# Language-model tower with recurrence, state-space and mixture-of-experts layers

A Trainium2 kernel in raw Bass, and a series of changes to it. Each change is traced through the code, then its result is given.

The kernel holds 2048 tokens as 16 tiles of 128 rows in `h` and runs them through a chain of layers, each engine following its own instruction stream. PE passes results to the other engines through four `BankQueue` objects of two PSUM banks each: a fill of key n waits for `emptied` at n - 1, a reader waits for `filled` at n + 1, and every key is meant to be counted once in `emptied`, in list order. In the first expert layer DVE adds a bias row into the eight-slot ring `y_of`, ACT squares each slot for its norm, Pool scales it into the ring `z_of`, and DVE adds the weighted result to `h`. In the second expert layer PE interleaves the shared experts (`y1`) with the routing: ranks of the chosen experts, then a slot list built from `pos_hot` (DVE) and `tile_hot` (Pool). Semaphores alone order the engines; DVE orders its own dependent steps with `link`, `settle` and `taken`.

## The inputs

The reference program's inputs, by name, type and shape:

~~~text
x: int32 [1, 2048]
L0_tok_conv_w: float32 [128, 8000, 3]
L0_attn_g: float32 [128]
L0_attn_W1: float32 [128, 128]
L0_attn_b1: float32 [128]
L0_attn_W2: float32 [128, 128]
L0_attn_b2: float32 [128]
L0_attn_dw_w: float32 [128, 128, 9]
L0_attn_dw_b: float32 [128]
L0_attn_pw_w: float32 [128, 128, 1]
L0_attn_pw_b: float32 [128]
L0_attn_Wi: float32 [128, 128]
L0_attn_bi: float32 [128]
L0_attn_Wr: float32 [128, 128]
L0_attn_br: float32 [128]
L0_attn_lam: float32 [128]
L0_attn_Wm1: float32 [128, 512]
L0_attn_bm1: float32 [512]
L0_attn_Wm2: float32 [512, 128]
L0_attn_bm2: float32 [128]
L0_ffn_Wg: float32 [128, 8]
L0_ffn_W1: float32 [8, 128, 128]
L0_ffn_b1: float32 [8, 128]
L0_ffn_W2: float32 [8, 128, 128]
L0_ffn_b2: float32 [8, 128]
L0_ffn_gamma: float32 [8, 128]
L0_ffn_beta: float32 [8, 128]
L1_attn_A: float32 [64, 64]
L1_attn_Bm: float32 [64, 128]
L1_attn_Cm: float32 [128, 64]
L1_attn_Dm: float32 [128, 128]
L1_attn_Wi: float32 [128, 128]
L1_attn_bi: float32 [128]
L1_attn_Wo: float32 [128, 128]
L1_attn_bo: float32 [128]
L1_attn_gamma: float32 [128]
L1_attn_beta: float32 [128]
L1_ffn_gate_w: float32 [16, 128]
L1_ffn_re_w1: float32 [16, 128, 512]
L1_ffn_re_b1: float32 [16, 512]
L1_ffn_re_w2: float32 [16, 512, 128]
L1_ffn_re_b2: float32 [16, 128]
L1_ffn_se_w1: float32 [2, 128, 512]
L1_ffn_se_b1: float32 [2, 512]
L1_ffn_se_w2: float32 [2, 512, 128]
L1_ffn_se_b2: float32 [2, 128]
~~~

## The kernel

This version passes the check below. Parts that the changes do not touch are left out, as marked.

~~~python
from contextlib import ExitStack
import concourse.bass as bass
from concourse import mybir
F32 = mybir.dt.float32
I32 = mybir.dt.int32
BF16 = mybir.dt.bfloat16
U32 = mybir.dt.uint32
ALU = mybir.AluOpType
ACT = mybir.ActivationFunctionType
AX = mybir.AxisListType
P = 128
T = 2048
NT = T // P
GT = 4
NG = NT // GT
GC = GT * P
TAPS0 = 3
K = 9
HALO = K // 2
MULT = 4
E0 = 8
E1 = 16
TOP1 = 4
SHARED = 2
ES = E1 + SHARED
FC = 4
NS = 64
LN_EPS = 1e-5
RMS_EPS = 1e-6
SQD = float(P) ** 0.5
SCAN_LEVELS = 7
POW_LEVELS = 4 + SCAN_LEVELS - 1
COLS = ["g", "b1", "b2", "dw_b", "pw_b", "bi", "br", "lam", "bm1_0", "bm1_1", "bm1_2", "bm1_3",
        "gamma", "beta"] + [f"moe_b1_{e}" for e in range(E0)]
ROW_BM2, ROW_BI, ROW_BO, ROW_B2, ROW_GAMMA = 0, 1, 2, 3, 3 + E0
ROWS = 3 + 2 * E0
FH = FC * P
XRING = 8
NACC = 4
RT = -(-(T * TOP1 // P + E1 - 1) // XRING) * XRING
LEAD = 3
GLEAD = 5
R_COMB = P
RW = P + E1
class BankQueue:
    def __init__(self, nc, ctx, name, banks, keys):
        self.banks = banks
        self.at = {key: n for n, key in enumerate(keys)}
        assert len(self.at) == len(keys)
        self.filled = ctx.enter_context(nc.semaphore(f"{name}_filled"))
        self.emptied = ctx.enter_context(nc.semaphore(f"{name}_emptied"))
        self.issued = 0
    def fill(self, pe, key):
        n = self.at[key]
        assert n == self.issued, (key, n, self.issued)
        self.issued += 1
        if n >= 2:
            pe.wait_ge(self.emptied, n - 1)
        return self.banks[n % 2]
    def full(self, eng, key):
        n = self.at[key]
        eng.wait_ge(self.filled, n + 1)
        return self.banks[n % 2]
    def taken(self, eng, key):
        eng.wait_ge(self.emptied, self.at[key] + 1)
def lm_tower_kernel(nc, ids, table, consts, cols, rows, attn_w, dw_w, wm1, wm2, moe_wg, moe_w1, moe_w2,
                    moe_beta, ssm_a, ssm_bT, ssm_c, ssm_d, ssm_wiT, ssm_woT, gate_wT, ffn_w1, ffn_w2, ffn_b1, ffn_b2,
                    consts_bf, slot_consts, rows_dram, sums_dram, out):
    with ExitStack() as ctx:
        def sb(name, shape, dt=F32):
            return ctx.enter_context(nc.sbuf_tensor(f"sb_{name}", shape, dt))
        def sem(name):
            return ctx.enter_context(nc.semaphore(name))
# ... lines 74 to 101 left out
        def column(name):
            n = COLS.index(name)
            return col[:, n:n + 1]
        def spread_row(at, n=1):
            return row[:, at * P:(at + n) * P]
        tok = sb("tok", [P, NT + 2], I32)
# ... lines 108 to 174 left out
        pst = ctx.enter_context(nc.psum_tensor("pst", [P, 8, GC], F32))
        bank = [pst[:, b, :] for b in range(8)]
        G, I = range(NG), range(NT)
        tr = BankQueue(nc, ctx, "transposed", bank[0:2],
                       [("xT_a", g) for g in G] + [("xT_b", g) for g in G] + [("xT_c", g) for g in G]
                       + [("combT0", g) for g in G] + [("xT_d", g) for g in G] + [("uT", g) for g in G]
                       + [("xT_e", g) for g in G] + [("list",)] + [("combT1", g) for g in G])
        ma = BankQueue(nc, ctx, "for_act", bank[2:4],
                       [("l2", g) for g in G] + [(w, c) for c in G for w in ("r", "i")]
                       + [("hid0", g, e) for g in G for e in range(E0)]
                       + [("hid1", g, e, f) for g in G for e in range(SHARED) for f in range(FC)])
        mv_keys = [("woC",), ("woD",)]
        for i in range(NT):
            mv_keys += [("q", i)] + ([("pow", i)] if i < POW_LEVELS else [])
        mv_keys += [("l1", g) for g in G] + [(w, c) for c in G for w in ("z", "lx")]
        mv_keys += [("wm1", g, m) for g in G for m in range(MULT)]
        mv_keys += [("state", i) for i in I] + [("carry", k) for k in range(SCAN_LEVELS)]
        mq = BankQueue(nc, ctx, "for_dve", bank[4:6], mv_keys)
        tm_keys = [("pT", g) for g in G] + [("out0", g) for g in G] + [("logit0", g) for g in G]
        tm_keys += [("beta0", g) for g in G] + [("y0", i, half) for i in I for half in range(2)]
        tm_keys += [("hm", g) for g in G] + [("y_ssm", g) for g in G] + [("logit1", g) for g in G]
        tm_keys += [("y1", 0), ("rank",), ("y1", 1), ("y1", 2), ("y1", 3)]
        tm_keys += [("b2", g) for g in G]
        tm = BankQueue(nc, ctx, "token_major", bank[6:8], tm_keys)
        ld_const = sem("ld_const")
        ld_ids = sem("ld_ids")
        ld_ssm = sem("ld_ssm")
        ld_attn = sem("ld_attn")
        ld_moe = sem("ld_moe")
        ld_rows = sem("ld_rows")
        ld_shared = sem("ld_shared")
        ld_w1 = sem("ld_w1")
        ld_w2 = sem("ld_w2")
# ... lines 208 to 240 left out
        x1_ready = sem("x1_ready")
        ssq_ready = sem("ssq_ready")
        base_ready = sem("base_ready")
        gelu_ready = sem("gelu_ready")
        hid_ready = sem("hid_ready")
        centered = sem("centered")
        exp0_ready = sem("exp0_ready")
        gate0_dve = sem("gate0_dve")
        comb0_ready = sem("comb0_ready")
        sq0_ready = sem("sq0_ready")
        sd0_ready = sem("sd0_ready")
        v0_ready = sem("v0_ready")
        moe_ready = sem("moe_ready")
        hb_ready = sem("hb_ready")
        h2_base = sem("h2_base")
        exp1_dve = sem("exp1_dve")
        exp1_act = sem("exp1_act")
        comb1_ready = sem("comb1_ready")
        acc_ready = sem("acc_ready")
        out_done = sem("out_done")
        X_A, X_B, X_C, X_D, X_U, X_E = (NG * n for n in range(6))
        V_A, V_C, V_D, V_U, V_E = (NG * n for n in range(5))
# ... lines 263 to 265 left out
        YR = 8
        def y_of(n):
            return early[:, 0:2, :].rearrange("p a (n c) -> p (a n) c", c=GC)[:, n % YR, :]
        def z_of(n):
            return early[:, 2:4, :].rearrange("p a (n c) -> p (a n) c", c=GC)[:, n % YR, :]
# ... lines 271 to 273 left out
        def routed_steps(eng, step, lead=LEAD):
            full = (RT - GLEAD - 1) // XRING
            for u in range(-lead, XRING):
                step(u, 0)
            with eng.Fori(1, full) as k:
                for u in range(XRING):
                    step(u, k)
            for u in range(XRING * full, RT):
                step(u, 0)
        block = ctx.enter_context(nc.Block())
        @block.sync
        def _(sp):
# ... lines 286 to 301 left out
            for dst, src in ((b1T, ffn_b1), (tri, consts_bf[:, 0:P]), (ones, consts_bf[:, P:2 * P])):
                sp.dma_start(dst[:], src).then_inc(ld_shared, 16)
            sp.wait_ge(blank_ready, 1)
            sp.wait_ge(x_ready, NG)
            sp.dma_start(rows_dram[T:T + P, :], blank[:]).then_inc(blank_stored, 16)
            for a in range(NACC):
                sp.dma_start(sums_dram[a].rearrange("(n p) c -> p n c", p=P),
                             blank[:, 0:P].unsqueeze(1).to_broadcast([P, NT + 1, P])).then_inc(blank_stored, 16)
            sp.wait_ge(tm.filled, tm.at[("y0", NT - 1, 1)] + 1)
            sp.dma_start(w_sh1[:], ffn_w1[:, E1:ES, :]).then_inc(ld_shared, 16)
            sp.dma_start(w_sh2[:], ffn_w2[:, E1:ES, :]).then_inc(ld_shared, 16)
            sp.dma_start(w_e2_all[:], ffn_w2[:, 0:E1, :].rearrange("p e f -> p (e f)")).then_inc(ld_w2, 16)
            sp.wait_ge(moe_ready, NT)
# ... lines 315 to 328 left out
        def _(pool):
            steps = [0]
            def link(ins):
                steps[0] += 1
                ins.then_inc(pool_step, 1)
                pool.wait_ge(pool_step, steps[0])
            nc.gpsimd.memset(blank[:], 0.0).then_inc(blank_ready, 1)
            link(nc.gpsimd.memset(gathered[:, NT + 1, :], 0.0))
            pool.wait_ge(ld_ids, 16)
            for j in range(NT + 2):
                n = P - 1 if j == NT + 1 else P
                g = max(0, min((j - 2) // GT, NG - 1))
                pool.indirect_dma_start(
                    out=gathered[0:n, j, :], out_offset=None, in_=table,
                    in_offset=bass.IndirectOffsetOnAxis(ap=tok[0:n, j:j + 1], axis=0)).then_inc(emb[g], 16)
            pool.wait_ge(ld_rows, 16)
            for g in G:
                s = slice(g * GT, (g + 1) * GT)
                pool.wait_ge(x1_ready, g + 1)
                link(nc.gpsimd.tensor_tensor(h[:, s, :], h[:, s, :], skip[:, s, :], ALU.add))
                nc.gpsimd.tensor_tensor(
                    h[:, s, :], h[:, s, :],
                    spread_row(ROW_BM2).unsqueeze(1).to_broadcast([P, GT, P]), ALU.add).then_inc(base_ready, 1)
            for n in range(2 * NT):
                tm.taken(pool, ("y0", n // 2, n % 2))
                if n >= YR:
                    pool.wait_ge(moe_ready, (n - YR) // 2 + 1)
                nc.gpsimd.tensor_tensor(z_of(n), y_of(n), spread_row(ROW_GAMMA + 4 * (n % 2), 4),
                                        ALU.mult).then_inc(v0_ready, 1)
            for g in G:
                s = slice(g * GT, (g + 1) * GT)
                pool.wait_ge(x_ready, X_D + g + 1)
                nc.gpsimd.tensor_tensor(
                    h[:, s, :], h[:, s, :],
                    spread_row(ROW_BO).unsqueeze(1).to_broadcast([P, GT, P]), ALU.add).then_inc(h2_base, 1)
            pool.wait_ge(pos_ready, 1)
            for i in I:
                if i >= 4:
                    pool.wait_ge(list_done, i - 3)
                for k in range(TOP1):
                    ins = nc.gpsimd.tensor_scalar(tile_hot[:, i % 4, k, :], tile_no, stile[:, k, i:i + 1],
                                                  id1[:, i:i + 1], ALU.is_equal, ALU.mult)
                ins.then_inc(tile_hot_ready, 1)
            pool.wait_ge(rows_stored, 16)
            pool.wait_ge(blank_stored, 16 * (1 + NACC))
            def gather_rows(n, k):
                pool.wait_ge(ids_ready, n + 1 + k * XRING)
                if n >= XRING or not isinstance(k, int):
                    pool.wait_ge(ry_emptied, n + 1 - XRING + k * XRING)
                pool.sem_inc(dma_started, 1)
                pool.indirect_dma_start(
                    out=xin[:, n % XRING, :], out_offset=None, in_=rows_dram,
                    in_offset=bass.IndirectOffsetOnAxis(ap=ids_in[:, n % XRING:n % XRING + 1], axis=0)
                    ).then_inc(gathered_in[n % XRING], 16)
            def add_rows(n, k):
                a = n % NACC
                pool.wait_ge(ry_emptied, n + 1 + k * XRING)
                if n >= NACC or not isinstance(k, int):
                    pool.wait_ge(summed[a], 16 * (n // NACC + k * (XRING // NACC)))
                pool.sem_inc(dma_started, 1)
                pool.indirect_dma_start(
                    out=sums_dram[a],
                    out_offset=bass.IndirectOffsetOnAxis(ap=ids_in[:, n % XRING:n % XRING + 1], axis=0),
                    in_=yout[:, a, :], in_offset=None, compute_op=ALU.add).then_inc(summed[a], 16)
            def step(s, k):
                if s + GLEAD < RT and s + GLEAD >= 0:
                    gather_rows(s + GLEAD, k)
                if s >= 0:
                    add_rows(s, k)
            routed_steps(pool, step, GLEAD)
        @block.scalar
        def _(act):
            def root(first, g):
                s = slice(g * GT, (g + 1) * GT)
                act.wait_ge(var_ready, first + g + 1)
                if first == V_A:
                    nc.scalar.activation(nrm[:, s], mv[:, s, 1], ACT.Sqrt, scale=float(P))
                nc.scalar.activation(std[:, s], mv[:, s, 1], ACT.Sqrt, bias=eps_ln).then_inc(std_ready, 1)
            def take_xT(key, g, scale=None, bias=None):
                src = tr.full(act, (key, g))
                dst = xT[:, g * GC:(g + 1) * GC]
                if scale is None:
                    nc.scalar.copy(dst, src).then_inc(tr.emptied, 1)
                elif bias is None:
                    nc.scalar.activation(dst, src, ACT.Copy, scale=scale).then_inc(tr.emptied, 1)
                else:
                    nc.scalar.activation(dst, src, ACT.Identity, scale=scale, bias=bias).then_inc(tr.emptied, 1)
            eps_ln = LN_EPS
            act.wait_ge(ld_const, 64)
# ... lines 418 to 425 left out
            for g in G:
                src = ma.full(act, ("l2", g))
                nc.scalar.activation(gl[:, g * GC:(g + 1) * GC], src, ACT.Gelu,
                                     bias=column("b2")).then_inc(ma.emptied, 1)
            for c in G:
                for key, dst, b in (("r", rg, "br"), ("i", ig, "bi")):
                    src = ma.full(act, (key, c))
                    nc.scalar.activation(dst[:, c * GC:(c + 1) * GC], src, ACT.Sigmoid,
                                         bias=column(b)).then_inc(ma.emptied, 1)
            ma.taken(act, ("i", NG - 1))
            act.wait_ge(lam_dve, 4)
            nc.scalar.activation(ra[:], rg[:], ACT.Exp, scale=lamv[:, 8:9]).then_inc(decay_ready, 1)
            nc.scalar.activation(rb[:], rg[:], ACT.Exp, scale=lamv[:, 9:10]).then_inc(decay_ready, 1)
            act.wait_ge(decay_ready, 2)
            nc.scalar.activation(rb[:], rb[:], ACT.Sqrt, scale=-1.0, bias=1.0).then_inc(decay_ready, 1)
            for g in G:
                act.wait_ge(x1_ready, g + 1)
# ... lines 443 to 451 left out
            for g in G:
                for m in range(MULT):
# ... lines 454 to 457 left out
                    nc.scalar.activation(zc[:, n % 2, :], src, ACT.Gelu,
                                         bias=column(f"bm1_{m}")).then_inc(gelu_ready, 1)
            for g in G:
                root(V_C, g)
# ... lines 462 to 465 left out
            for g in G:
                src = tr.full(act, ("combT0", g))
                nc.scalar.copy(combT[0:E0, g * GC:(g + 1) * GC], src[0:E0, :]).then_inc(tr.emptied, 1)
            def hidden0(g):
                if g >= 2:
                    act.wait_ge(tm.filled, tm.at[("y0", (g - 1) * GT - 1, 1)] + 1)
                for e in range(E0):
                    src = ma.full(act, ("hid0", g, e))
                    nc.scalar.activation(hid0[:, g % 2, e, :], src, ACT.Relu,
                                         bias=column(f"moe_b1_{e}")).then_inc(ma.emptied, 1)
            def squares(i):
                for half in range(2):
                    tm.taken(act, ("y0", i, half))
                    y = y_of(2 * i + half)
                    for q in range(4):
                        e = 4 * half + q
                        ins = nc.scalar.activation(sq[:, half, q * P:(q + 1) * P], y[:, q * P:(q + 1) * P],
                                                   ACT.Square, accum_out=ss[:, i, e:e + 1])
                ins.then_inc(sq0_ready, 1)
                act.wait_ge(sq0_ready, i + 1)
                nc.scalar.activation(ss[:, i, :], ss[:, i, :], ACT.Sqrt, scale=1.0 / P,
                                     bias=eps_ln).then_inc(sd0_ready, 1)
            hidden0(0)
            for g in G:
                if g + 1 < NG:
                    hidden0(g + 1)
                for i in range(g * GT, (g + 1) * GT):
# ... lines 493 to 496 left out
                take_xT("xT_d", g)
            for g in G:
                root(V_U, g)
            for g in G:
                take_xT("uT", g, scale=column("gamma"), bias=column("beta"))
            for g in G:
                root(V_E, g)
            for g in G:
                take_xT("xT_e", g)
            def hidden1(g, e):
                n = g * SHARED + e
                if g and e < SHARED - 1:
                    act.wait_ge(hid1_used, g)
                elif g:
                    act.wait_ge(tm.filled, tm.at[("y1", g - 1)] + 1)
                for f in range(FC):
                    b = (E1 + e) * FC + f
                    src = ma.full(act, ("hid1", g, e, f))
                    nc.scalar.activation(hid1[:, n % 2, f, :], src, ACT.Gelu,
                                         bias=b1T[:, b:b + 1]).then_inc(ma.emptied, 1)
            act.wait_ge(ld_shared, 80)
            act.wait_ge(exp1_dve, 1)
            nc.scalar.activation(lg1[:], lg1[:], ACT.Exp).then_inc(exp1_act, 1)
            hidden1(0, 0)
            act.wait_ge(exp1_dve, 2)
            nc.scalar.activation(top[:, :, 0:TOP1], top[:, :, 0:TOP1], ACT.Exp).then_inc(exp1_act, 1)
            hidden1(0, 1)
            for g in range(1, NG):
                for e in range(SHARED):
                    hidden1(g, e)
            src = tr.full(act, ("list",))
            nc.scalar.copy(list_f[:], src[:, 0:RT]).then_inc(tr.emptied, 1)
            for g in G:
                src = tr.full(act, ("combT1", g))
                nc.scalar.copy(combT[:, g * GC:(g + 1) * GC], src[0:ES, :]).then_inc(tr.emptied, 1)
            act.wait_ge(slot_ready, 1)
            def step(s, k):
                n = s + 1
                if n < 0 or n >= RT:
                    return
                at = k * XRING + n
                act.wait_ge(rt_filled, at + 1)
                e = act.value_load(expert_of[0:1, bass.ds(at, 1)], min_val=0, max_val=E1 - 1)
                for f in range(FC):
                    ins = nc.scalar.activation(hT[:, n % 2, f, :], bank[4 + n % 2][:, f * P:(f + 1) * P],
                                               ACT.Gelu, bias=b1T[:, bass.ds(e * FC + f, 1)])
                ins.then_inc(rt_emptied, 1)
            routed_steps(act, step)
        @block.vector
        def _(dve):
            steps = [0]
            def mark(ins):
                steps[0] += 1
                ins.then_inc(dve_step, 1)
            def settle():
                dve.wait_ge(dve_step, steps[0])
            def link(ins):
                mark(ins)
                settle()
            def stats(src, g):
                for i in range(g * GT, (g + 1) * GT):
                    ins = nc.vector.bn_stats(bn[:, i, :], src[:, i, :])
                link(ins)
                for i in range(g * GT, (g + 1) * GT):
                    ins = nc.vector.bn_aggr(mv[:, i, :], bn[:, i, :])
                ins.then_inc(var_ready, 1)
            def normalise(src, dst, first, g, scale=None, signal=True):
                s = slice(g * GT, (g + 1) * GT)
                if scale is None:
                    dve.wait_ge(std_ready, first + g + 1)
                    link(nc.vector.reciprocal(rstd[:, s], std[:, s]))
                    scale = rstd
                for i in range(g * GT, (g + 1) * GT):
                    ins = nc.vector.tensor_scalar(dst[:, i, :], src[:, i, :], mv[:, i, 0:1],
                                                  scale[:, i:i + 1], ALU.subtract, ALU.mult)
                if signal:
                    ins.then_inc(x_ready, 1)
                else:
                    mark(ins)
            def copy_out(queue, key, dst, rows=P, width=GC):
                src = queue.full(dve, key)
                nc.vector.tensor_copy(dst, src[0:rows, 0:width]).then_inc(queue.emptied, 1)
# ... lines 579 to 672 left out
            for g in G:
                for m in range(MULT):
# ... lines 675 to 677 left out
                    if m == 0 and g >= 2:
                        dve.wait_ge(tm.filled, tm.at[("out0", g - 2)] + 1)
                    mark(nc.vector.scalar_tensor_tensor(
                        out=hidm[:, g % 2, m, :], in0=src, scalar=column(f"bm1_{m}"), in1=zc[:, n % 2, :],
# ... lines 682 to 721 left out
            def one_hot(dst, tmp, k, weight, n, keep=None):
                out_ = dst if k == 0 else tmp
                io = iota[:, 0:n].unsqueeze(1).to_broadcast([P, NT, n])
                hit = out_ if keep is None else keep
                link(nc.vector.tensor_tensor(hit, io, topf[:, :, k:k + 1].to_broadcast([P, NT, n]), ALU.is_equal))
                link(nc.vector.tensor_tensor(out_, hit, weight.to_broadcast([P, NT, n]), ALU.mult))
                if k:
                    link(nc.vector.tensor_tensor(dst, dst, tmp, ALU.add))
            comb0 = comb[:, :, 0:E0]
            for k in range(2):
                one_hot(comb0, hot[:, :, 0:E0], k, sm[:, 2 + k, :].unsqueeze(2), E0)
            dve.sem_inc(comb0_ready, 1)
            for g in G:
                s = slice(g * GT, (g + 1) * GT)
                src = tm.full(dve, ("beta0", g)).rearrange("p (i f) -> p i f", i=GT)
                nc.vector.tensor_tensor(h[:, s, :], src, h[:, s, :], ALU.add).then_inc(tm.emptied, 1)
            tm.taken(dve, ("beta0", NG - 1))
            def take_y(n):
                if n >= YR:
                    dve.wait_ge(sd0_ready, (n - YR) // 2 + 1)
                    dve.wait_ge(v0_ready, n - YR + 1)
                src = tm.full(dve, ("y0", n // 2, n % 2))
                nc.vector.tensor_tensor(y_of(n), src, spread_row(ROW_B2 + 4 * (n % 2), 4),
                                        ALU.add).then_inc(tm.emptied, 1)
            def add_tiles(i):
                dve.wait_ge(sd0_ready, i + 2)
                dve.wait_ge(v0_ready, 2 * (i + 2))
                link(nc.vector.reciprocal(sc[:, i:i + 2, :], ss[:, i:i + 2, :]))
                link(nc.vector.tensor_tensor(sc[:, i:i + 2, :], sc[:, i:i + 2, :], comb[:, i:i + 2, 0:E0], ALU.mult))
                for e in range(E0):
                    for t in (i, i + 1):
                        z = z_of(2 * t + e // 4)[:, (e % 4) * P:(e % 4 + 1) * P]
                        if e:
                            dve.wait_ge(dve_step, steps[0] - 1)
                        mark(nc.vector.scalar_tensor_tensor(out=h[:, t, :], in0=z, scalar=sc[:, t, e:e + 1],
                                                            in1=h[:, t, :], op0=ALU.mult, op1=ALU.add))
                    if e % 2 == 1 and i + 2 < NT:
                        take_y(2 * (i + 2) + e // 2)
                settle()
                dve.sem_inc(moe_ready, 2)
            for n in range(4):
                take_y(n)
            for i in range(0, NT, 2):
                add_tiles(i)
                if (i + 2) % GT == 0:
                    stats(h, i // GT)
            for g in G:
                normalise(h, xn, V_D, g)
            for g in G:
                s = slice(g * GT, (g + 1) * GT)
                src = tm.full(dve, ("hm", g)).rearrange("p (i f) -> p i f", i=GT)
                nc.vector.tensor_tensor(skip[:, s, :], src,
                                        spread_row(ROW_BI).unsqueeze(1).to_broadcast([P, GT, P]),
                                        ALU.add).then_inc(tm.emptied, 1)
                tm.taken(dve, ("hm", g))
                stats(skip, g)
            for g in G:
                normalise(skip, xn, V_U, g)
# ... lines 780 to 785 left out
            for k in range(SCAN_LEVELS):
                w = P - 2 ** k
                src = mq.full(dve, ("carry", k))
                nc.vector.tensor_tensor(carry[:, 1 + 2 ** k:P + 1], carry[:, 1 + 2 ** k:P + 1],
                                        src[0:NS, 0:w], ALU.add).then_inc(mq.emptied, 1)
                mq.taken(dve, ("carry", k))
            for g in G:
                s = slice(g * GT, (g + 1) * GT)
                dve.wait_ge(h2_base, g + 1)
                src = tm.full(dve, ("y_ssm", g)).rearrange("p (i f) -> p i f", i=GT)
                nc.vector.tensor_tensor(h[:, s, :], src, h[:, s, :], ALU.add).then_inc(tm.emptied, 1)
                tm.taken(dve, ("y_ssm", g))
                stats(h, g)
            def take_shared(g):
                s = slice(g * GT, (g + 1) * GT)
                src = tm.full(dve, ("y1", g)).rearrange("p (i f) -> p i f", i=GT)
                nc.vector.scalar_tensor_tensor(out=h[:, s, :], in0=src, scalar=1.0 / SHARED, in1=h[:, s, :],
                                               op0=ALU.mult, op1=ALU.add).then_inc(tm.emptied, 1)
            for g in G:
                normalise(h, xn, V_E, g)
            for g in G:
                src = tm.full(dve, ("logit1", g))[:, 0:GT * E1].rearrange("p (i e) -> p i e", i=GT)
                nc.vector.tensor_copy(lg1[:, g * GT:(g + 1) * GT, :], src).then_inc(tm.emptied, 1)
            tm.taken(dve, ("logit1", NG - 1))
            link(nc.vector.tensor_reduce(sm[:, 0, :], lg1[:], AX.X, ALU.max))
            nc.vector.tensor_tensor(lg1[:], lg1[:], sm[:, 0, :].unsqueeze(2).to_broadcast([P, NT, E1]),
                                    ALU.subtract).then_inc(exp1_dve, 1)
# ... lines 813 to 824 left out
            link(nc.vector.tensor_copy(sm[:, 2, :], top[:, :, 0]))
            nc.vector.tensor_tensor(top[:, :, 0:TOP1], top[:, :, 0:TOP1],
                                    sm[:, 2, :].unsqueeze(2).to_broadcast([P, NT, TOP1]),
                                    ALU.subtract).then_inc(exp1_dve, 1)
            dve.wait_ge(exp1_act, 2)
            link(nc.vector.tensor_reduce(sm[:, 3, :], top[:, :, 0:TOP1], AX.X, ALU.add))
            link(nc.vector.reciprocal(sm[:, 3, :], sm[:, 3, :]))
            link(nc.vector.tensor_tensor(top[:, :, 0:TOP1], top[:, :, 0:TOP1],
                                         sm[:, 3, :].unsqueeze(2).to_broadcast([P, NT, TOP1]), ALU.mult))
            comb1 = comb[:, :, 0:E1]
            for k in range(TOP1):
                one_hot(comb1, hot[:], k, top[:, :, k:k + 1], E1, choice[:, k])
            dve.sem_inc(comb1_ready, 1)
            link(nc.vector.tensor_tensor(hot[:], choice[:, 0], choice[:, 1], ALU.add))
            link(nc.vector.tensor_tensor(hot[:], hot[:], choice[:, 2], ALU.add))
            nc.vector.tensor_tensor(chosen[:], hot[:], choice[:, 3], ALU.add).then_inc(chosen_ready, 1)
            nc.vector.tensor_copy(x_row[:, :, R_COMB:], comb[:, :, 0:E1]).then_inc(rows_ready, 1)
            mark(nc.vector.memset(cnt[:, 5, :], 1.0))
            take_shared(0)
            src = tm.full(dve, ("rank",))
            mark(nc.vector.tensor_copy(rank[:], src[:, 0:NT * E1].rearrange("p (i e) -> p i e", i=NT)))
            nc.vector.tensor_scalar(cnt[:, 0, :], src[:, NT * E1:NT * E1 + E1], float(P - 1), None,
                                    ALU.add).then_inc(tm.emptied, 1)
            tm.taken(dve, ("rank",))
            link(nc.vector.tensor_copy(cnt_i[:], cnt[:, 0, :]))
            link(nc.vector.tensor_scalar(cnt_i[:], cnt_i[:], P.bit_length() - 1, None, ALU.arith_shift_right))
            link(nc.vector.tensor_copy(cnt[:, 1, :], cnt_i[:]))
            link(nc.vector.tensor_tensor_scan(cnt[:, 2, :], cnt[:, 5, :], cnt[:, 1, :], 0.0, ALU.mult, ALU.add))
            link(nc.vector.tensor_tensor(cnt[:, 3, :], cnt[:, 2, :], cnt[:, 1, :], ALU.subtract))
            link(nc.vector.tensor_scalar(cnt[:, 4, :], cnt[:, 3, :], float(P), None, ALU.mult))
            link(nc.vector.tensor_tensor(rank[:], rank[:], cnt[:, 4, :].unsqueeze(1).to_broadcast([P, NT, E1]),
                                         ALU.add))
            for k in range(TOP1):
                mark(nc.vector.tensor_tensor(choice[:, k], choice[:, k], rank[:], ALU.mult))
            settle()
            link(nc.vector.tensor_reduce(slot_f[:], choice[:], AX.X, ALU.add))
            link(nc.vector.tensor_copy(slot[:], slot_f[:]))
            link(nc.vector.tensor_scalar(slot_bits[:], slot[:], P.bit_length() - 1, None, ALU.arith_shift_right))
            mark(nc.vector.tensor_copy(stile[:], slot_bits[:]))
            settle()
            nc.vector.scalar_tensor_tensor(out=spos[:], in0=stile[:], scalar=-float(P), in1=slot_f[:],
                                           op0=ALU.mult, op1=ALU.add).then_inc(pos_ready, 1)
            dve.wait_ge(pos_ready, 1)
            for i in I:
                if i >= 4:
                    dve.wait_ge(list_done, i - 3)
                for k in range(TOP1):
                    ins = nc.vector.tensor_scalar(pos_hot[:, i % 4, k, :], pos_no, spos[:, k, i:i + 1], None,
                                                  ALU.is_equal)
                ins.then_inc(pos_hot_ready, 1)
                if i == 3:
                    take_shared(1)
            take_shared(2)
            link(nc.vector.tensor_tensor(past[:], tile_no[0:1, :].unsqueeze(2).to_broadcast([1, RT, E1]),
                                         cnt[0:1, 2, :].unsqueeze(1).to_broadcast([1, RT, E1]), ALU.is_ge))
            link(nc.vector.tensor_reduce(expert_f[:], past[:], AX.X, ALU.add))
            link(nc.vector.tensor_scalar(expert_of[:], expert_f[:], float(E1 - 1), None, ALU.min))
            tr.taken(dve, ("list",))
            link(nc.vector.tensor_scalar(unused[:], list_f[:], 0.0, spare1, ALU.is_equal, ALU.mult))
            link(nc.vector.scalar_tensor_tensor(out=list_f[:], in0=list_f[:], scalar=-1.0, in1=unused[:],
                                                op0=ALU.add, op1=ALU.add))
            nc.vector.tensor_copy(slot_list[:], list_f[:]).then_inc(slot_ready, 1)
            take_shared(3)
            for g in G:
                s = slice(g * GT, (g + 1) * GT)
                src = tm.full(dve, ("b2", g)).rearrange("p (i f) -> p i f", i=GT)
                nc.vector.tensor_tensor(h[:, s, :], src, h[:, s, :], ALU.add).then_inc(tm.emptied, 1)
            tm.taken(dve, ("b2", NG - 1))
# ... lines 893 to 928 left out
        def _(pe):
            def mm(out_, lhsT, rhs, start=True, stop=True):
                return nc.tensor.matmul(out_, lhsT, rhs, start=start, stop=stop)
            def transpose_group(key, g, first):
                pe.wait_ge(x_ready, first + g + 1)
                dst = tr.fill(pe, (key, g))
                for j in range(GT):
                    ins = nc.tensor.transpose(dst[:, j * P:(j + 1) * P], xn[:, g * GT + j, :], ident[:])
                ins.then_inc(tr.filled, 1)
            pe.wait_ge(ld_ssm, 96)
            A, AT = w_a[:, 0:NS], w_a[:, NS:2 * NS]
# ... lines 940 to 943 left out
            for i in I:
# ... lines 945 to 947 left out
                if i < POW_LEVELS:
                    if i:
                        mq.taken(pe, ("pow", i - 1))
                    N, NT_ = (A, AT) if i == 0 else (powers[:, i, 0:NS], powers[:, i, NS:2 * NS])
# ... lines 952 to 958 left out
            for g in G:
                tr.taken(pe, ("xT_a", g))
                x = xT[:, g * GC:(g + 1) * GC]
                mm(mq.fill(pe, ("l1", g)), w_attn[:, 0, :], x).then_inc(mq.filled, 1)
                mm(ma.fill(pe, ("l2", g)), w_attn[:, 1, :], x).then_inc(ma.filled, 1)
            mq.taken(pe, ("l1", NG - 1))
            for c in G:
# ... lines 966 to 972 left out
                x = lx[:, c * GC:(c + 1) * GC]
                mm(ma.fill(pe, ("r", c)), w_attn[:, 4, :], x).then_inc(ma.filled, 1)
                mm(ma.fill(pe, ("i", c)), w_attn[:, 3, :], x).then_inc(ma.filled, 1)
            for g in G:
                pe.wait_ge(prod_ready, g + 1)
# ... lines 978 to 1008 left out
            def combine_transposed(key, n, ready):
                pe.wait_ge(ready, 1)
                for g in G:
                    dst = tr.fill(pe, (key, g))
                    for j in range(GT):
                        ins = nc.tensor.transpose(dst[0:n, j * P:(j + 1) * P], comb[:, g * GT + j, 0:n], ident[:])
                    ins.then_inc(tr.filled, 1)
            def weighted_rows(key, ckey, n, w):
                for g in G:
                    tr.taken(pe, (ckey, g))
                    dst = tm.fill(pe, (key, g))
                    for j in range(GT):
                        i = g * GT + j
                        ins = mm(dst[:, j * P:(j + 1) * P], combT[0:n, i * P:(i + 1) * P], w[:])
                    ins.then_inc(tm.filled, 1)
            def hidden0(g):
                for e in range(E0):
                    mm(ma.fill(pe, ("hid0", g, e)), w_e1[:, e, :],
                       xT[:, g * GC:(g + 1) * GC]).then_inc(ma.filled, 1)
            combine_transposed("combT0", E0, comb0_ready)
            weighted_rows("beta0", "combT0", E0, w_beta)
# ... lines 1030 to 1081 left out
            for g in G:
# ... lines 1083 to 1087 left out
                ins.then_inc(tm.filled, 1)
            def hidden1(g, e):
                for f in range(FC):
                    mm(ma.fill(pe, ("hid1", g, e, f)), w_sh1[:, e, f * P:(f + 1) * P],
                       xT[:, g * GC:(g + 1) * GC]).then_inc(ma.filled, 1)
            def ranks():
                pe.wait_ge(chosen_ready, 1)
                dst = tm.fill(pe, ("rank",))
                mm(dst[:, 0:NT * E1], tri[:], chosen[:].rearrange("p i e -> p (i e)"), True, False)
                for d in range(1, NT):
                    mm(dst[:, d * E1:NT * E1], ones[:], chosen[:, 0:NT - d, :].rearrange("p i e -> p (i e)"),
                       False, d == NT - 1)
                for i in I:
                    ins = mm(dst[:, NT * E1:(NT + 1) * E1], ones[:], chosen[:, i, :], i == 0, i == NT - 1)
                ins.then_inc(tm.filled, 1)
            def list_tiles(lo, hi):
                for i in range(lo, hi):
                    dst = tr.fill(pe, ("list",)) if i == 0 else tr.banks[tr.at[("list",)] % 2]
                    pe.wait_ge(pos_hot_ready, i + 1)
                    pe.wait_ge(tile_hot_ready, i + 1)
                    for k in range(TOP1):
                        ins = mm(dst[:, 0:RT], pos_hot[:, i % 4, k, :], tile_hot[:, i % 4, k, :],
                                 i == 0 and k == 0, i == NT - 1 and k == TOP1 - 1)
                    ins.then_inc(tr.filled if i == NT - 1 else list_done, 1)
            pe.wait_ge(ld_shared, 80)
            hidden1(0, 0)
            for g in G:
                dst = tm.fill(pe, ("y1", g))
                for e in range(SHARED):
                    n = g * SHARED + e
                    if n + 1 < SHARED * NG:
                        hidden1((n + 1) // SHARED, (n + 1) % SHARED)
                    ma.taken(pe, ("hid1", g, e, FC - 1))
                    for j in range(GT):
                        for f in range(FC):
                            ins = nc.tensor.matmul(
                                dst[:, j * P:(j + 1) * P], hid1[:, n % 2, f, j * P:(j + 1) * P],
                                w_sh2[:, e, f * P:(f + 1) * P], start=(e == 0 and j == 0 and f == 0),
                                stop=(e == SHARED - 1 and j == GT - 1 and f == FC - 1), skip_group_check=True)
                    if e < SHARED - 1:
                        ins.then_inc(hid1_used, 1)
                        if g == 2:
                            list_tiles(6, NT)
                ins.then_inc(tm.filled, 1)
                if g == 0:
                    ranks()
                if g == 1:
                    list_tiles(0, 6)
            combine_transposed("combT1", ES, comb1_ready)
            weighted_rows("b2", "combT1", ES, w_b2)
            for q in (tr, ma, mq, tm):
                pe.wait_ge(q.emptied, len(q.at))
            pe.wait_ge(ld_w1, 16)
            pe.wait_ge(ld_w2, 16)
            pe.wait_ge(slot_ready, 1)
            loaded = {}
            def expert(n, k):
                if (n, id(k)) not in loaded:
                    loaded[n, id(k)] = pe.value_load(expert_of[0:1, bass.ds(n + k * XRING, 1)],
                                                     min_val=0, max_val=E1 - 1)
                return loaded[n, id(k)]
            def free(emptied, n, k):
                if n >= 2 or not isinstance(k, int):
                    pe.wait_ge(emptied, n - 1 + k * XRING)
# ... lines 1152 to 1182 left out
def kernel(**inputs):
# ... lines 1184 to 1199 left out
    numbers = np.concatenate([np.arange(T).reshape(P, NT) + 1, T + 1 + np.arange(P)[:, None],
                              np.tile(np.arange(P), (P, 1)), np.tile(np.arange(RT), (P, 1))], axis=1)
# ... lines 1202 to 1235 left out
    args = [nc.dram_tensor(f"in_{k}", a.shape, mybir.dt.from_np(a.dtype), kind="ExternalInput").ap()
            for k, a in arrays.items()]
    args.append(nc.dram_tensor("rows", (T + P, RW), F32, kind="Internal").ap())
    args.append([nc.dram_tensor(f"sums{a}", (T + P, P), F32, kind="Internal").ap() for a in range(NACC)])
    args.append(nc.dram_tensor("out", (1, T, P), F32, kind="ExternalOutput").ap())
# ... lines 1241 to 1244 left out
~~~

## The check

Each version is built for the chip and then run in the instruction-level simulator with its race detector on. The run must end, and the outputs must be finite and agree with the reference within bounds. A version can fail by a data race (a PSUM bank conflict among them), a semaphore race, a deadlock, NaN or inf, wrong values, a read of memory that it has not written, or a refusal by the build. The simulator fills memory that was never written with NaN and refuses most reads of bytes that still belong to an earlier tile.

## Change 1, to the kernel above

~~~diff
--- before.py
+++ after.py
@@ -193,7 +193,7 @@
         tm_keys = [("pT", g) for g in G] + [("out0", g) for g in G] + [("logit0", g) for g in G]
         tm_keys += [("beta0", g) for g in G] + [("y0", i, half) for i in I for half in range(2)]
         tm_keys += [("hm", g) for g in G] + [("y_ssm", g) for g in G] + [("logit1", g) for g in G]
-        tm_keys += [("y1", 0), ("rank",), ("y1", 1), ("y1", 2), ("y1", 3)]
+        tm_keys += [("y1", 0), ("y1", 1), ("rank",), ("y1", 2), ("y1", 3)]
         tm_keys += [("b2", g) for g in G]
         tm = BankQueue(nc, ctx, "token_major", bank[6:8], tm_keys)
         ld_const = sem("ld_const")
@@ -247,7 +247,9 @@
         exp0_ready = sem("exp0_ready")
         gate0_dve = sem("gate0_dve")
         comb0_ready = sem("comb0_ready")
+        y0_ready = sem("y0_ready")
         sq0_ready = sem("sq0_ready")
+        ss0_ready = sem("ss0_ready")
         sd0_ready = sem("sd0_ready")
         v0_ready = sem("v0_ready")
         moe_ready = sem("moe_ready")
@@ -350,7 +352,7 @@
                     h[:, s, :], h[:, s, :],
                     spread_row(ROW_BM2).unsqueeze(1).to_broadcast([P, GT, P]), ALU.add).then_inc(base_ready, 1)
             for n in range(2 * NT):
-                tm.taken(pool, ("y0", n // 2, n % 2))
+                pool.wait_ge(y0_ready, n + 1)
                 if n >= YR:
                     pool.wait_ge(moe_ready, (n - YR) // 2 + 1)
                 nc.gpsimd.tensor_tensor(z_of(n), y_of(n), spread_row(ROW_GAMMA + 4 * (n % 2), 4),
@@ -475,7 +477,7 @@
                                          bias=column(f"moe_b1_{e}")).then_inc(ma.emptied, 1)
             def squares(i):
                 for half in range(2):
-                    tm.taken(act, ("y0", i, half))
+                    act.wait_ge(y0_ready, 2 * i + half + 1)
                     y = y_of(2 * i + half)
                     for q in range(4):
                         e = 4 * half + q
@@ -503,27 +505,23 @@
                 root(V_E, g)
             for g in G:
                 take_xT("xT_e", g)
-            def hidden1(g, e):
-                n = g * SHARED + e
-                if g and e < SHARED - 1:
-                    act.wait_ge(hid1_used, g)
-                elif g:
-                    act.wait_ge(tm.filled, tm.at[("y1", g - 1)] + 1)
-                for f in range(FC):
-                    b = (E1 + e) * FC + f
-                    src = ma.full(act, ("hid1", g, e, f))
-                    nc.scalar.activation(hid1[:, n % 2, f, :], src, ACT.Gelu,
-                                         bias=b1T[:, b:b + 1]).then_inc(ma.emptied, 1)
-            act.wait_ge(ld_shared, 80)
             act.wait_ge(exp1_dve, 1)
             nc.scalar.activation(lg1[:], lg1[:], ACT.Exp).then_inc(exp1_act, 1)
-            hidden1(0, 0)
             act.wait_ge(exp1_dve, 2)
             nc.scalar.activation(top[:, :, 0:TOP1], top[:, :, 0:TOP1], ACT.Exp).then_inc(exp1_act, 1)
-            hidden1(0, 1)
-            for g in range(1, NG):
+            act.wait_ge(ld_shared, 80)
+            for g in G:
                 for e in range(SHARED):
-                    hidden1(g, e)
+                    n = g * SHARED + e
+                    if g and e < SHARED - 1:
+                        act.wait_ge(hid1_used, g)
+                    elif g:
+                        act.wait_ge(tm.filled, tm.at[("y1", g - 1)] + 1)
+                    for f in range(FC):
+                        b = (E1 + e) * FC + f
+                        src = ma.full(act, ("hid1", g, e, f))
+                        nc.scalar.activation(hid1[:, n % 2, f, :], src, ACT.Gelu,
+                                             bias=b1T[:, b:b + 1]).then_inc(ma.emptied, 1)
             src = tr.full(act, ("list",))
             nc.scalar.copy(list_f[:], src[:, 0:RT]).then_inc(tr.emptied, 1)
             for g in G:
@@ -743,6 +741,8 @@
                 src = tm.full(dve, ("y0", n // 2, n % 2))
                 nc.vector.tensor_tensor(y_of(n), src, spread_row(ROW_B2 + 4 * (n % 2), 4),
                                         ALU.add).then_inc(tm.emptied, 1)
+                tm.taken(dve, ("y0", n // 2, n % 2))
+                dve.sem_inc(y0_ready, 1)
             def add_tiles(i):
                 dve.wait_ge(sd0_ready, i + 2)
                 dve.wait_ge(v0_ready, 2 * (i + 2))
@@ -835,12 +835,13 @@
             for k in range(TOP1):
                 one_hot(comb1, hot[:], k, top[:, :, k:k + 1], E1, choice[:, k])
             dve.sem_inc(comb1_ready, 1)
+            take_shared(0)
             link(nc.vector.tensor_tensor(hot[:], choice[:, 0], choice[:, 1], ALU.add))
             link(nc.vector.tensor_tensor(hot[:], hot[:], choice[:, 2], ALU.add))
             nc.vector.tensor_tensor(chosen[:], hot[:], choice[:, 3], ALU.add).then_inc(chosen_ready, 1)
             nc.vector.tensor_copy(x_row[:, :, R_COMB:], comb[:, :, 0:E1]).then_inc(rows_ready, 1)
             mark(nc.vector.memset(cnt[:, 5, :], 1.0))
-            take_shared(0)
+            take_shared(1)
             src = tm.full(dve, ("rank",))
             mark(nc.vector.tensor_copy(rank[:], src[:, 0:NT * E1].rearrange("p (i e) -> p i e", i=NT)))
             nc.vector.tensor_scalar(cnt[:, 0, :], src[:, NT * E1:NT * E1 + E1], float(P - 1), None,
@@ -872,9 +873,8 @@
                     ins = nc.vector.tensor_scalar(pos_hot[:, i % 4, k, :], pos_no, spos[:, k, i:i + 1], None,
                                                   ALU.is_equal)
                 ins.then_inc(pos_hot_ready, 1)
-                if i == 3:
-                    take_shared(1)
-            take_shared(2)
+                if i == NT // 2:
+                    take_shared(2)
             link(nc.vector.tensor_tensor(past[:], tile_no[0:1, :].unsqueeze(2).to_broadcast([1, RT, E1]),
                                          cnt[0:1, 2, :].unsqueeze(1).to_broadcast([1, RT, E1]), ALU.is_ge))
             link(nc.vector.tensor_reduce(expert_f[:], past[:], AX.X, ALU.add))
@@ -1126,12 +1126,12 @@
                                 stop=(e == SHARED - 1 and j == GT - 1 and f == FC - 1), skip_group_check=True)
                     if e < SHARED - 1:
                         ins.then_inc(hid1_used, 1)
-                        if g == 2:
+                        if g == NG - 1:
                             list_tiles(6, NT)
                 ins.then_inc(tm.filled, 1)
-                if g == 0:
+                if g == 1:
                     ranks()
-                if g == 1:
+                if g == 2:
                     list_tiles(0, 6)
             combine_transposed("combT1", ES, comb1_ready)
             weighted_rows("b2", "combT1", ES, w_b2)
~~~

The change moves ("rank",) behind ("y1", 1) in tm_keys and shifts ranks, list_tiles, the take_shared calls and ACT's Exp steps accordingly, and gates the readers of y_of on a new y0_ready. Two things are to be checked: whether PE's fills and DVE's takes follow tm_keys without a circular wait through list_tiles, and whether y0_ready rises only after take_y's write has landed.

The new list gives ("y1", 0) index 60, ("y1", 1) 61, ("rank",) 62, ("y1", 2) 63 and ("y1", 3) 64. ACT runs both Exp steps before any Gelu of the shared experts, so DVE gets past `exp1_act`, and PE completes ("y1", 0) and ("y1", 1) without `chosen_ready`. `take_shared(0)` brings `emptied` to 61, which the fill of ("rank",) needs; `chosen_ready` rises before `take_shared(1)`. DVE thus drains 60, 61 and 62, and `tm.taken(dve, ("rank",))` gets its 63.

`list_tiles(0, 6)` raises `list_done` six times. DVE needs 5 at `i == NT // 2`, and the ("y1", 2) it takes there was filled before that list began. `list_tiles(6, NT)` sits inside ("y1", 3), whose fill needs 63. No wait closes on itself.

In `take_y` the `tensor_tensor` that writes `y_of(n)` carries the increment for index 16 + n. `tm.taken` then waits for 17 + n, a count that only this completion supplies, and `dve.sem_inc(y0_ready, 1)` follows. Readers awaiting n + 1 find the slot written.

Verdict: it passes the check.

Result: the version passed the check.

## Change 2, on top of change 1

~~~diff
--- before.py
+++ after.py
@@ -755,16 +755,16 @@
                             dve.wait_ge(dve_step, steps[0] - 1)
                         mark(nc.vector.scalar_tensor_tensor(out=h[:, t, :], in0=z, scalar=sc[:, t, e:e + 1],
                                                             in1=h[:, t, :], op0=ALU.mult, op1=ALU.add))
-                    if e % 2 == 1 and i + 2 < NT:
-                        take_y(2 * (i + 2) + e // 2)
                 settle()
                 dve.sem_inc(moe_ready, 2)
-            for n in range(4):
-                take_y(n)
-            for i in range(0, NT, 2):
-                add_tiles(i)
-                if (i + 2) % GT == 0:
-                    stats(h, i // GT)
+            for i in range(0, NT + 2, 2):
+                if i < NT:
+                    for n in range(2 * i, 2 * i + 4):
+                        take_y(n)
+                if i >= 2:
+                    add_tiles(i - 2)
+                    if i % GT == 0:
+                        stats(h, i // GT - 1)
             for g in G:
                 normalise(h, xn, V_D, g)
             for g in G:
@@ -873,8 +873,9 @@
                     ins = nc.vector.tensor_scalar(pos_hot[:, i % 4, k, :], pos_no, spos[:, k, i:i + 1], None,
                                                   ALU.is_equal)
                 ins.then_inc(pos_hot_ready, 1)
-                if i == NT // 2:
-                    take_shared(2)
+                if i in (3, 11):
+                    take_shared(i // 8)
+            take_shared(2)
             link(nc.vector.tensor_tensor(past[:], tile_no[0:1, :].unsqueeze(2).to_broadcast([1, RT, E1]),
                                          cnt[0:1, 2, :].unsqueeze(1).to_broadcast([1, RT, E1]), ALU.is_ge))
             link(nc.vector.tensor_reduce(expert_f[:], past[:], AX.X, ALU.add))
~~~

The change moves the take_y calls out of add_tiles into a loop that runs two tiles ahead, and places take_shared calls at steps 3 and 11 of the pos_hot loop and after it. Two things are to be checked: whether take_y's waits still protect the y_of ring without a circular wait, and whether each ("y1", g) is added to h and counted in tm.emptied exactly once.

Pass i of the new loop takes n = 2i to 2i + 3 and then runs `add_tiles(i - 2)`. For n of 8 and more, `take_y` waits for `sd0_ready` up to i - 2 and `v0_ready` up to 2i - 4, which cover ACT's and Pool's reads of the old slot. `add_tiles(i - 4)`, one pass earlier, has already waited for exactly those counts. The ring is protected and no circle arises.

In the version it starts from, `take_shared(0)` and `take_shared(1)` stand ahead of the ("rank",) drain, and they remain. `i // 8` is 0 at step 3 and 1 at step 11, so both keys are taken again. `emptied` is 63 after ("rank",), 64 after step 3 and 65 after step 11.

("b2", 0) has index 65 and shares bank 7 with ("y1", 2), index 63. Its fill waits for 64, which step 3 has supplied. The latest DVE step that PE is ordered behind is the one that raises `pos_hot_ready` to 16, and it stands before `take_shared(2)`. So `weighted_rows` writes bank 7 unordered against that read. The repeated adds also spoil `h`, but only a finished run would compare it.

Verdict: it fails with a data race.

Result: the version failed with a data race.

~~~text
PsumBankConflict: PSUM bank conflict (core 0): PE WRITE(pst) and the earlier DVE READ(pst) both use PSUM bank 7, partitions 0-31, and nothing orders them: the earlier instruction is DVE instruction #847 and engine PE is only synchronized with DVE instructions through #846. Two engines may not access one 2048-byte PSUM bank within the same 32-partition quadrant at the same time, reads included and whether or not their bytes overlap (here partitions 0-127 on DVE and 0-127 on PE): the bank is one single-ported RAM per partition and the hardware does not arbitrate. On trn2 the NEFF runs to completion and NRT reports TRAINIUM_NC_ERROR_TYPE_PSUM_COLLISION (NRT_EXEC_COMPLETED_WITH_ERR, code 1004), a colliding read can return corrupted data and a colliding Activation or DVE write is mostly dropped; measured for every pairing of a PE write, an Activation read or write and a DVE read or write in one block, clean across quadrants and across banks. Order the two with a semaphore wait, or put them on different banks. (neuron-cc's scheduler fences such pairs, in a pass concourse does not run; Tile serializes the accesses to each PSUM bank.)
[cut]
~~~

## Change 3, on top of change 1

~~~diff
--- before.py
+++ after.py
@@ -193,7 +193,7 @@
         tm_keys = [("pT", g) for g in G] + [("out0", g) for g in G] + [("logit0", g) for g in G]
         tm_keys += [("beta0", g) for g in G] + [("y0", i, half) for i in I for half in range(2)]
         tm_keys += [("hm", g) for g in G] + [("y_ssm", g) for g in G] + [("logit1", g) for g in G]
-        tm_keys += [("y1", 0), ("y1", 1), ("rank",), ("y1", 2), ("y1", 3)]
+        tm_keys += [("y1", 0), ("rank",), ("y1", 1), ("y1", 2), ("y1", 3)]
         tm_keys += [("b2", g) for g in G]
         tm = BankQueue(nc, ctx, "token_major", bank[6:8], tm_keys)
         ld_const = sem("ld_const")
@@ -481,7 +481,7 @@
                     y = y_of(2 * i + half)
                     for q in range(4):
                         e = 4 * half + q
-                        ins = nc.scalar.activation(sq[:, half, q * P:(q + 1) * P], y[:, q * P:(q + 1) * P],
+                        ins = nc.scalar.activation(sq[:, 0, q * P:(q + 1) * P], y[:, q * P:(q + 1) * P],
                                                    ACT.Square, accum_out=ss[:, i, e:e + 1])
                 ins.then_inc(sq0_ready, 1)
                 act.wait_ge(sq0_ready, i + 1)
@@ -513,10 +513,8 @@
             for g in G:
                 for e in range(SHARED):
                     n = g * SHARED + e
-                    if g and e < SHARED - 1:
-                        act.wait_ge(hid1_used, g)
-                    elif g:
-                        act.wait_ge(tm.filled, tm.at[("y1", g - 1)] + 1)
+                    if n >= 2:
+                        act.wait_ge(hid1_used, n - 1)
                     for f in range(FC):
                         b = (E1 + e) * FC + f
                         src = ma.full(act, ("hid1", g, e, f))
@@ -755,16 +753,16 @@
                             dve.wait_ge(dve_step, steps[0] - 1)
                         mark(nc.vector.scalar_tensor_tensor(out=h[:, t, :], in0=z, scalar=sc[:, t, e:e + 1],
                                                             in1=h[:, t, :], op0=ALU.mult, op1=ALU.add))
-                    if e % 2 == 1 and i + 2 < NT:
-                        take_y(2 * (i + 2) + e // 2)
                 settle()
                 dve.sem_inc(moe_ready, 2)
-            for n in range(4):
-                take_y(n)
-            for i in range(0, NT, 2):
-                add_tiles(i)
-                if (i + 2) % GT == 0:
-                    stats(h, i // GT)
+            for i in range(0, NT + 2, 2):
+                if i < NT:
+                    for n in range(2 * i, 2 * i + 4):
+                        take_y(n)
+                if i >= 2:
+                    add_tiles(i - 2)
+                    if i % GT == 0:
+                        stats(h, i // GT - 1)
             for g in G:
                 normalise(h, xn, V_D, g)
             for g in G:
@@ -796,11 +794,6 @@
                 nc.vector.tensor_tensor(h[:, s, :], src, h[:, s, :], ALU.add).then_inc(tm.emptied, 1)
                 tm.taken(dve, ("y_ssm", g))
                 stats(h, g)
-            def take_shared(g):
-                s = slice(g * GT, (g + 1) * GT)
-                src = tm.full(dve, ("y1", g)).rearrange("p (i f) -> p i f", i=GT)
-                nc.vector.scalar_tensor_tensor(out=h[:, s, :], in0=src, scalar=1.0 / SHARED, in1=h[:, s, :],
-                                               op0=ALU.mult, op1=ALU.add).then_inc(tm.emptied, 1)
             for g in G:
                 normalise(h, xn, V_E, g)
             for g in G:
@@ -835,13 +828,16 @@
             for k in range(TOP1):
                 one_hot(comb1, hot[:], k, top[:, :, k:k + 1], E1, choice[:, k])
             dve.sem_inc(comb1_ready, 1)
-            take_shared(0)
+            def take_shared(g):
+                s = slice(g * GT, (g + 1) * GT)
+                src = tm.full(dve, ("y1", g)).rearrange("p (i f) -> p i f", i=GT)
+                nc.vector.scalar_tensor_tensor(out=h[:, s, :], in0=src, scalar=1.0 / SHARED, in1=h[:, s, :],
+                                               op0=ALU.mult, op1=ALU.add).then_inc(tm.emptied, 1)
             link(nc.vector.tensor_tensor(hot[:], choice[:, 0], choice[:, 1], ALU.add))
             link(nc.vector.tensor_tensor(hot[:], hot[:], choice[:, 2], ALU.add))
             nc.vector.tensor_tensor(chosen[:], hot[:], choice[:, 3], ALU.add).then_inc(chosen_ready, 1)
             nc.vector.tensor_copy(x_row[:, :, R_COMB:], comb[:, :, 0:E1]).then_inc(rows_ready, 1)
             mark(nc.vector.memset(cnt[:, 5, :], 1.0))
-            take_shared(1)
             src = tm.full(dve, ("rank",))
             mark(nc.vector.tensor_copy(rank[:], src[:, 0:NT * E1].rearrange("p (i e) -> p i e", i=NT)))
             nc.vector.tensor_scalar(cnt[:, 0, :], src[:, NT * E1:NT * E1 + E1], float(P - 1), None,
@@ -873,8 +869,9 @@
                     ins = nc.vector.tensor_scalar(pos_hot[:, i % 4, k, :], pos_no, spos[:, k, i:i + 1], None,
                                                   ALU.is_equal)
                 ins.then_inc(pos_hot_ready, 1)
-                if i == NT // 2:
-                    take_shared(2)
+                if i in (3, 11):
+                    take_shared(i // 8)
+            take_shared(2)
             link(nc.vector.tensor_tensor(past[:], tile_no[0:1, :].unsqueeze(2).to_broadcast([1, RT, E1]),
                                          cnt[0:1, 2, :].unsqueeze(1).to_broadcast([1, RT, E1]), ALU.is_ge))
             link(nc.vector.tensor_reduce(expert_f[:], past[:], AX.X, ALU.add))
@@ -1126,13 +1123,13 @@
                                 stop=(e == SHARED - 1 and j == GT - 1 and f == FC - 1), skip_group_check=True)
                     if e < SHARED - 1:
                         ins.then_inc(hid1_used, 1)
-                        if g == NG - 1:
-                            list_tiles(6, NT)
                 ins.then_inc(tm.filled, 1)
+                if g == 0:
+                    ranks()
                 if g == 1:
-                    ranks()
+                    list_tiles(0, 6)
                 if g == 2:
-                    list_tiles(0, 6)
+                    list_tiles(6, NT)
             combine_transposed("combT1", ES, comb1_ready)
             weighted_rows("b2", "combT1", ES, w_b2)
             for q in (tr, ma, mq, tm):
~~~

The change returns ("rank",) to the place after ("y1", 0), moves the take_y, take_shared and list_tiles calls, puts both squares halves in sq[:, 0], and gates hid1 reuse on hid1_used at n - 1. Two things are to be checked: whether hid1_used reaches every count ACT awaits, and whether DVE drains tm in tm_keys order so that its wait on ("rank",) can be met.

PE raises `hid1_used` only where `e < SHARED - 1`, four times in all, while ACT now awaits up to 6. The circle closes already at n = 3: ACT wants 2, which PE gives after the e = 0 products of group 1. Ahead of those PE issues `hidden1(1, 1)`, whose third fill needs ("hid1", 1, 1, 0) emptied by the waiting ACT.

("rank",) has index 61, but ("y1", 0) is now taken only at step 3. `tm.full` can be met; `tm.taken(dve, ("rank",))` wants 62, where 60 drains plus ("rank",) make 61. DVE would hang too.

Both faults lie behind `squares`. In `squares(0)`, half 0 writes `sq[:, 0, 0:P]` at q = 0, and half 1 writes the same slice four instructions later. The only wait between them is `y0_ready` at 2, which DVE raises; ACT's own wait, `sq0_ready`, follows both halves. The second write is not ordered behind the first. This data race is met first, because `add_tiles(0)` awaits `sd0_ready` 2 from `squares`, so neither stream reaches `hid1` or ("rank",) earlier.

Verdict: it fails with a data race.

Result: the version failed with a data race.

~~~text
RaceCondition: Single-core race (core 0)
WRITE(sb_sq) without proper synchronization with prior op WRITE(sb_sq) which is Activation instruction #99, but this WRITE is only synchronized with Activation instructions through #96.
Prior Instruction I-877 : ACT Activation wait:S[y0_ready]>=1 out=[dt.float32@sb_sq_set:[[1024, 128], [1, 128]], dt.float32@sb_ss_set:[[128, 128], [1, 1]]] in=[dt.float32@sb_early_set:[[8192, 128], [1, 128]], 0, 1, 0] func=ActivationFunctionType.Square 
Current Instruction I-882 : ACT Activation wait:S[y0_ready]>=2 out=[dt.float32@sb_sq_set:[[1024, 128], [1, 128]], dt.float32@sb_ss_set+4:[[128, 128], [1, 1]]] in=[dt.float32@sb_early_set+512:[[8192, 128], [1, 128]], 0, 1, 0] func=ActivationFunctionType.Square 
~~~

## Change 4, on top of change 1

~~~diff
--- before.py
+++ after.py
@@ -477,7 +477,7 @@
                                          bias=column(f"moe_b1_{e}")).then_inc(ma.emptied, 1)
             def squares(i):
                 for half in range(2):
-                    act.wait_ge(y0_ready, 2 * i + half + 1)
+                    tm.taken(act, ("y0", i, half))
                     y = y_of(2 * i + half)
                     for q in range(4):
                         e = 4 * half + q
@@ -755,16 +755,16 @@
                             dve.wait_ge(dve_step, steps[0] - 1)
                         mark(nc.vector.scalar_tensor_tensor(out=h[:, t, :], in0=z, scalar=sc[:, t, e:e + 1],
                                                             in1=h[:, t, :], op0=ALU.mult, op1=ALU.add))
-                    if e % 2 == 1 and i + 2 < NT:
-                        take_y(2 * (i + 2) + e // 2)
                 settle()
                 dve.sem_inc(moe_ready, 2)
-            for n in range(4):
-                take_y(n)
-            for i in range(0, NT, 2):
-                add_tiles(i)
-                if (i + 2) % GT == 0:
-                    stats(h, i // GT)
+            for i in range(0, NT + 2, 2):
+                if i < NT:
+                    for n in range(2 * i, 2 * i + 4):
+                        take_y(n)
+                if i >= 2:
+                    add_tiles(i - 2)
+                    if i % GT == 0:
+                        stats(h, i // GT - 1)
             for g in G:
                 normalise(h, xn, V_D, g)
             for g in G:
~~~

The change makes squares wait on tm.emptied instead of y0_ready, and moves the take_y calls from inside add_tiles to a loop that takes two tiles ahead of the adds. Two things are to be checked: whether the tm.emptied count that squares awaits implies that y_of holds the finished sum, and whether take_y's waits on sd0_ready and v0_ready can be met before the next add_tiles.

In `tm_keys` the y0 key of n = 2 * i + half has index 16 + n, so `tm.taken(act, ("y0", i, half))` waits for `emptied` at 17 + n. DVE waits for 16 with `tm.taken(dve, ("beta0", NG - 1))` before its first `take_y`, then takes n = 0 to 31 in order. Each count sits on the `tensor_tensor` that writes `y_of(n)`, and the Trainium skill's PSUM page says that an engine-attached update fires on completion. `take_y` also awaits its own count before the next one. Count 17 + n therefore means that the sum in `y_of(n)` is finished.

Pass i takes n = 2i to 2i + 3. From n = 8 this needs `sd0_ready` up to i - 2 and `v0_ready` up to 2i - 4, the very counts that `add_tiles(i - 4)` awaited in the pass before. The following `add_tiles(i - 2)` needs i and 2i, which come from slots up to 2i - 1, all taken by pass i - 2. Pool's `z_of` needs `moe_ready` of at most i - 4 there, and i - 2 has been given. No wait depends on itself.

Verdict: it passes the check.

Result: the version passed the check.

## Change 5, on top of change 4

~~~diff
--- before.py
+++ after.py
@@ -352,7 +352,7 @@
                     h[:, s, :], h[:, s, :],
                     spread_row(ROW_BM2).unsqueeze(1).to_broadcast([P, GT, P]), ALU.add).then_inc(base_ready, 1)
             for n in range(2 * NT):
-                pool.wait_ge(y0_ready, n + 1)
+                tm.taken(pool, ("y0", n // 2, n % 2))
                 if n >= YR:
                     pool.wait_ge(moe_ready, (n - YR) // 2 + 1)
                 nc.gpsimd.tensor_tensor(z_of(n), y_of(n), spread_row(ROW_GAMMA + 4 * (n % 2), 4),
@@ -477,7 +477,7 @@
                                          bias=column(f"moe_b1_{e}")).then_inc(ma.emptied, 1)
             def squares(i):
                 for half in range(2):
-                    tm.taken(act, ("y0", i, half))
+                    act.wait_ge(y0_ready, 2 * i + half + 1)
                     y = y_of(2 * i + half)
                     for q in range(4):
                         e = 4 * half + q
~~~

The change swaps two waits: Pool's z_of loop now waits on tm.emptied through tm.taken, and squares on ACT now waits on y0_ready. Two things are to be checked: whether the tm.emptied count Pool awaits implies that take_y's write of y_of(n) has landed, and whether y0_ready at 2 * i + half + 1 implies the same for the half that squares reads.

`tm.taken(pool, ("y0", n // 2, n % 2))` resolves to `emptied` at 17 + n, since the y0 keys begin at index 16. DVE has seen 16 through `tm.taken(dve, ("beta0", NG - 1))` before `take_y(0)`, and the 32 calls then follow in order of n, four a pass. The count for n is attached to the `tensor_tensor` that writes `y_of(n)`, and by the Trainium skill's PSUM page such an update fires when the instruction completes. Pool therefore reads a finished slot. Its other wait, `moe_ready` at (n - YR) // 2 + 1, still keeps it off a `z_of` slot that DVE has yet to read.

`y0_ready` is raised once per `take_y`, by `dve.sem_inc(y0_ready, 1)` placed behind DVE's own `tm.taken` for the same key. After n + 1 increments, slots 0 to n are written. ACT's half is n = 2 * i + half, so its wait for 2 * i + half + 1 names exactly that write. The last wait is 32, and the passes i = 0 to 14 supply 8 times 4 = 32.

Verdict: it passes the check.

Result: the version passed the check.
